# A change to a kernel

A Trainium2 kernel in raw Bass. Each change is traced through the code before it is run; then its result is given, and at the end why.

## The inputs

From the reference program:

~~~python
kernel_name = 'mk_macaron_d2_jaxref_r8_4c7148'
~~~

The reference program's inputs, by name, type and shape:

~~~text
L0_attn_x_bld: float32 [8, 512, 128]
L0_attn_Wq: float32 [128, 16, 64]
L0_attn_Wkv_down: float32 [128, 32]
L0_attn_Wk_up: float32 [32, 16, 64]
L0_attn_Wv_up: float32 [32, 16, 64]
L0_attn_Wout: float32 [16, 64, 128]
L0_ffn_W1: float32 [128, 512]
L0_ffn_b1: float32 [512]
L0_ffn_W2: float32 [512, 128]
L0_ffn_b2: float32 [128]
L1_attn_W_attn: float32 [128, 384]
L1_attn_W_proj: float32 [128, 128]
L1_ffn_w_gate: float32 [352, 128]
L1_ffn_w_up: float32 [352, 128]
L1_ffn_w_down: float32 [128, 352]
~~~

## The kernel

This version passes the check below. Parts that the changes do not touch are left out, as marked.

~~~python
from contextlib import ExitStack
import numpy as np
import concourse.bass as bass
from concourse import mybir
F32 = mybir.dt.float32
F32R = mybir.dt.float32r
BF16 = mybir.dt.bfloat16
U32 = mybir.dt.uint32
ALU = mybir.AluOpType
ACT = mybir.ActivationFunctionType
AX = mybir.AxisListType.X
P = 128
B, L, D = 8, 512, 128
# ... lines 14 to 17 left out
G = 4
# ... lines 19 to 21 left out
FI = 352
FT = (FI + P - 1) // P
FR = FI - (FT - 1) * P
BLK = 16
EPS = 1e-5
NEG = -1e30
ROWS = 96
UNITS = 10
PCOL = (0, 512, 1024, 896)
PW = 1280
DECAYED = ((0, 384), (512, PW))
NAT_PIECES = (((0, 3, 0),), ((0, 0, 0), (0, 2, 128)), ((1, 3, 0),), ((1, 0, 0), (1, 2, 128)),
              ((0, 1, 0), (1, 1, 256)))
# ... lines 35 to 41 stand in the diff
class Quant:
    def __init__(self, scale, inv, mg):
        self.scale, self.inv, self.mg = scale, inv, mg
class Neighbours:
    def __init__(self, prev, cur, next):
        self.prev, self.cur, self.next = prev, cur, next
class LayerSems:
    def __init__(self, sem, i):
# ... lines 50 to 55 left out
        self.tr = sem(f"l{i}_tr")
# ... lines 57 to 65 left out
class AttentionSems(LayerSems):
    def __init__(self, sem, i):
# ... lines 68 to 74 left out
        self.hi = sem(f"l{i}_hi")
# ... lines 76 to 99 left out
class Fp4Sems(LayerSems):
    def __init__(self, sem, i):
        LayerSems.__init__(self, sem, i)
        self.pq = sem(f"l{i}_pq")
        self.dq = sem(f"l{i}_dq")
# ... lines 105 to 122 left out
MID = Neighbours(cur=True, prev=True, next=True)
LAST = Neighbours(cur=True, prev=True, next=False)
DRAIN = Neighbours(cur=False, prev=True, next=False)
def target(kind, b, par, g, lag):
    s = g - lag
    if 0 <= s < NG:
        return (b, par, s) if kind.cur else None
# ... lines 130 to 136 stand in the diff
        body(i * 2, 0, MID)
# ... lines 138 to 143 stand in the diff
    if kind.next and (g, u) == (2, 0):
        found.append("turn")
    if kind.next and (g, u) == (3, 0) and latent:
        found.append("latent")
    if kind.next and (g, u) == (3, 1 if latent else UNITS - 1):
        found.append("values")
    if u == 2 and target(kind, 0, 0, g, 1):
# ... lines 151 to 153 left out
    if kind.prev and g == 3 and 4 <= u < 4 + NG:
        found.append("spread")
# ... lines 156 to 160 left out
def wait(eng, sem, count):
    if not (isinstance(count, int) and count <= 0):
        eng.wait_ge(sem, count)
def ln_raw(dve, k, s, b):
    if k.x_ready[s.layer] is not None:
# ... lines 166 to 169 left out
def ln_moments(dve, k, s, b):
# ... lines 171 to 176 left out
    dve.tensor_scalar(k.ve[:, :], k.mv[:, :, 1], EPS, None, ALU.add).then_inc(s.ve, 1)
def ln_stats(dve, k, s, b):
    ln_raw(dve, k, s, b)
    ln_moments(dve, k, s, b)
def ln_rstd(pool, k, s, b):
    pool.wait_ge(s.ve, b + 1)
    pool.tensor_tensor(k.rstd[:, :], k.ve[:, :], k.half_neg[:, :], ALU.pow).then_inc(s.rstd, 1)
def ln_apply(dve, k, s, b, free, tiles=range(T)):
    if tiles[0] == 0:
        dve.wait_ge(s.rstd, b + 1)
        wait(dve, free, b)
    for t in tiles:
        last = dve.tensor_scalar(k.nrm[:, t, :], k.x[:, b, t, :], k.mv[:, t, 0:1],
# ... lines 190 to 197 stand in the diff
        last = pe.transpose(dst[:, t * P:(t + 1) * P], src[:, t, :], k.ident[:, :])
    return last
def mlp_tensor(pe, k, s):
    def turn(b):
        pe.wait_ge(s.n, b + 1)
        wait(pe, s.nT, b)
        turn_tiles(pe, k, k.bank[4], k.nrm).then_inc(s.tr, 1)
    def body(b, more):
        pe.wait_ge(s.nT, b + 1)
        for c in range(C1):
            wait(pe, s.h, b * C1 + (c - 1))
            pe.matmul(k.bank[c % 2][:, :], k.w1[:, c * P:(c + 1) * P], k.nT[:, :],
                      start=True, stop=True).then_inc(s.hp, 1)
        if more:
            turn(b + 1)
        pe.wait_ge(s.h, b * C1 + C1)
        wait(pe, s.res, b)
        for t in range(T):
            for c in range(C1):
                last = pe.matmul(k.bank[5][:, t * P:(t + 1) * P], k.hT[:, c, t * P:(t + 1) * P],
                                 k.w2[:, c, :], start=(c == 0), stop=(c == C1 - 1))
        last.then_inc(s.y, 1)
    turn(0)
    body(0, True)
    with pe.Fori(1, B - 1) as b:
        body(b, True)
    body(B - 1, False)
def mlp_scalar(act, k, s):
    def turned(b):
        act.wait_ge(s.tr, b + 1)
        act.activation(k.nT[:, :], k.bank[4][:, :], ACT.Copy).then_inc(s.nT, 1)
    def body(b, more):
        for c in range(C1):
            act.wait_ge(s.hp, b * C1 + (c + 1))
            act.activation(k.hT[:, c, :], k.bank[c % 2][:, :], ACT.Relu,
                           bias=k.b1[:, c:c + 1]).then_inc(s.h, 1)
        if more:
            turned(b + 1)
    turned(0)
    body(0, True)
# ... lines 238 to 271 stand in the diff
    key_rows = ROWS + 2 if latent else ROWS + 2 * G
    free = [[], []]
    turn_of = [0]
    def spare():
        i = turn_of[0]
        turn_of[0] = 1 - i
        for sem, count in free[i]:
# ... lines 279 to 306 left out
    def maxima(b, par, g):
        i, out = spare()
        pe.wait_ge(s.nm, NG * b + (g + 1))
        for t in range(T):
            src = k.mm[:, t, ROWS:ROWS + 2 * G] if latent else k.mm[:, t, :]
            rows = 2 * G if latent else ROWS + 2 * G
            last = pe.transpose(out[0:rows, t * P:(t + 1) * P], src, k.ident[:, :])
        last.then_inc(s.mt, 1)
        free[i] = [(s.mr, NG * b + (g + 1))]
    def main(b, par, g, u):
# ... lines 317 to 330 left out
        first, more = MAIN_PIECES[u % 5][0][2], len(MAIN_PIECES[u % 5])
        step = MAIN_PIECES[u % 5][-1][2] - first
        if more == 1:
            diagonal, mask = out[:, first:first + P], k.mask_k[:, :]
        else:
            diagonal = out[:, :].rearrange("p (n c) -> p n c", c=P)[:, first // P::step // P, :]
            mask = k.mask_k[:, :].unsqueeze(1).to_broadcast([P, 2, P])
        last = pe.matmul(diagonal, k.ident_b[:, :], mask, start=False, stop=True)
        last.then_inc(s.main, 1)
    def sums(b, par, g, j):
# ... lines 341 to 347 left out
        for h in range(G):
            if latent:
                c0, c1 = (0, P) if j == 0 else (P, L)
                src = k.probs[:, g % 2, h, 0:P] if j == 0 else k.psum[:, g % 2, h, :]
                start, stop = g == 0 and j == 0, g == NG - 1 and j == 1
            else:
                c0, c1 = j * P, L
                src = k.probs[:, g % 2, h, PCOL[j]:PCOL[j] + L - j * P]
                start, stop = g == 0 and j == 0, g == NG - 1 and j == T - 1
            last = pe.matmul(k.bank[5][h * 32:(h + 1) * 32, c0:c1], k.dsel[:, g, :], src,
# ... lines 358 to 383 left out
    def project(b, par, g, what):
# ... lines 385 to 390 left out
        else:
            w, done, hi, lo = ((k.wq5, s.q, s.qh, s.ql) if what == "queries" else
# ... lines 393 to 395 left out
            free[i] = [(hi, NG * b + (g + 1)), (lo, NG * b + (g + 1))]
    def turn(b):
        i, out = spare()
        pe.wait_ge(s.n, b + 1)
        turn_tiles(pe, k, out, k.nrm).then_inc(s.tr, 1)
# ... lines 401 to 416 left out
    def spread(b, g):
        i, out = spare()
        if g == 0:
            pe.wait_ge(s.rd, NG * b + NG)
        pe.matmul(out[:, :], k.bsel[:, g, :], k.rden[:, :], start=True, stop=True)\
          .then_inc(s.bc, 1)
        free[i] = [(s.yn, NG * b + (g + 1))]
# ... lines 424 to 433 left out
    def body(b, par, kind):
        if kind is FIRST:
            left = [(s.ql, 2)] if latent else [(s.ql, 2), (s.kl, 2)]
        elif isinstance(b, int) and b == 1:
            left = [(s.mr, NG - 1), (s.ql, NG + 2)] if latent else [(s.v, 2), (s.ql, NG + 2)]
        else:
            left = [(s.yn, NG * b - NG) if not kind.cur else (s.ql, NG * b + 2),
                    (s.res, b - 1)]
        free[0], free[1], turn_of[0] = left, left, 0
        for g in range(NG):
            lag = [target(kind, b, par, g, n) for n in range(5)]
            ahead = target(kind, b, par, g, -2)
            for u in range(UNITS):
                if lag[0]:
                    natural(*lag[0], u)
                if lag[2]:
                    main(*lag[2], u)
                for job in jobs(kind, g, u, latent):
                    if job == "turn":
                        turn(b + 1)
                    elif job == "latent":
                        latent_rows(b + 1)
                    elif job == "values":
                        batch_values(b + 1)
                    elif job == "maxima":
                        maxima(*lag[1])
                    elif job == "spread":
                        spread(b - 1, u - 4)
                    elif job == "output":
                        output(b - 1, 1 - par)
                    else:
                        project(*ahead, job)
                if u % 2 == 1 and u < 2 * T:
                    if lag[3] and not latent:
                        sums(*lag[3], u // 2)
                    if lag[pv_lag]:
                        values(*lag[pv_lag], u // 2)
                if latent and u == UNITS - 2 and lag[3]:
                    sums(*lag[3], 0)
                    sums(*lag[3], 1)
# ... lines 474 to 480 left out
    for_batches(pe, body)
def att_scalar(act, k, s, latent):
# ... lines 483 to 497 left out
    def exps(b, par, g, u):
# ... lines 499 to 505 left out
        src = k.bank[2 + u % 2]
        h, j, _ = MAIN_PIECES[u % 5][0]
        head = 2 * (u // 5) + h
        if j == 2:
            act.activation(k.probs[:, g % 2, head:head + 2, PCOL[2]:],
                           src[:, :].rearrange("p (h c) -> p h c", h=2), ACT.Exp).then_inc(s.ex, 1)
        else:
            act.activation(k.probs[:, g % 2, head, PCOL[j]:PCOL[j] + 512], src[:, :], ACT.Exp)\
# ... lines 514 to 527 left out
    def turned(b):
        bank = spare()
        act.wait_ge(s.tr, b + 1)
# ... lines 531 to 544 left out
    def body(b, par, kind):
        turn_of[0] = 0
        for g in range(NG):
            lag = [target(kind, b, par, g, n) for n in range(5)]
            ahead = target(kind, b, par, g, -2)
            for u in range(UNITS):
                if lag[2]:
                    exps(*lag[2], u)
                for job in jobs(kind, g, u, latent):
                    if job == "turn":
                        turned(b + 1)
                    elif job == "latent":
                        latent_rows(b + 1, 1 - par)
                    elif job == "values":
                        batch_values(b + 1, 1 - par)
                    elif job == "maxima":
                        maxima(*lag[1])
                    elif job in ("queries", "keys"):
                        project(*ahead, job)
                    else:
                        spare()
                if u == UNITS - 2 and lag[pv_lag]:
                    pb, pp, pg = lag[pv_lag]
                    act.wait_ge(s.pv, NG * pb + (pg + 1))
                    act.activation(k.yT[:, pp, pg, :], k.bank[4][:, :], ACT.Copy).then_inc(s.yt, 1)
            if g == 2 and kind.prev:
                act.wait_ge(s.den, NG * b if latent else b)
                wait(act, s.rd, NG * b - NG)
                act.activation(k.den_sb[:, :], k.bank[5][:, :], ACT.Copy).then_inc(s.dsb, 1)
    turned(0)
    if latent:
        latent_rows(0, 0)
    batch_values(0, 0)
    for g in (0, 1):
# ... lines 579 to 585 stand in the diff
        turn_of[0] = 1 - i
        return k.bank[6 + i]
    def top(b, par, g, u):
        n = 4 * UNITS * b + (UNITS * g + u)
        dve.wait_ge(s.nat, n + 1)
        dve.memset(k.gate_dve[:, 1 + u:2 + u], 0.0)
        src = k.bank[u % 2]
        j = 2 * (u // 5)
        for h, i, c in NAT_PIECES[u % 5]:
            w = (i + 1) * P
            last = dve.tensor_tensor_reduce(
                src[:, c:c + w], src[:, c:c + w], k.mask_q[:, L - w:], -1.0, -NEG,
                ALU.add, ALU.min, k.nmax[:, g % 2, i, j + h:j + h + 1])
        last.then_inc(s.mx, 1)
    def split_top(b, par, g):
        dve.wait_ge(s.mx, 4 * UNITS * b + UNITS * (g + 1))
        wait(dve, s.mt, NG * b + g)
        hi, lo = k.mm[:, :, ROWS:ROWS + G], k.mm[:, :, ROWS + G:ROWS + 2 * G]
        dve.tensor_copy(hi.bitcast(F32R), k.nmax[:, g % 2, :, :]).then_inc(s.hi, 1)
        dve.wait_ge(s.hi, NG * b + (g + 1))
        dve.tensor_tensor(lo, k.nmax[:, g % 2, :, :], hi, ALU.subtract).then_inc(s.nm, 1)
    def project(b, par, g, what):
        bank = spare()
        if latent:
# ... lines 610 to 612 left out
            dve.tensor_tensor(k.qpair[:, c + 1, :], bank[:, :], k.qpair[:, c, :].bitcast(F32),
                              ALU.subtract).then_inc(s.ql, 1)
        elif what == "queries":
            dve.wait_ge(s.qh, NG * b + (g + 1))
            lo = k.qpair[32:64, g, :]
            dve.tensor_tensor(lo, bank[32:64, :], lo.bitcast(F32), ALU.subtract).then_inc(s.ql, 1)
        else:
            dve.wait_ge(s.kh, NG * b + (g + 1))
            lo = k.kst[64:96, g % 2, :]
            dve.tensor_tensor(lo, bank[64:96, :], lo.bitcast(F32), ALU.subtract).then_inc(s.kl, 1)
    def latent_rows(b, par):
        bank = spare()
        dve.wait_ge(s.kh, b + 1)
        lo = k.kst[64:96, par, :]
        dve.tensor_tensor(lo, bank[64:96, :], lo.bitcast(F32), ALU.subtract).then_inc(s.kl, 1)
    def inverse(b, n):
# ... lines 629 to 632 left out
        dve.reciprocal(k.rden[:, c:c + P], k.den_sb[:, c:c + P]).then_inc(s.rd, 1)
    def normalise(b, par, g):
# ... lines 635 to 638 left out
        dve.tensor_tensor(y, y, bank[:, :], ALU.mult).then_inc(s.yn, 1)
    def residual(b):
# ... lines 641 to 643 left out
        dve.tensor_tensor(xs, bank[:, :], xs, ALU.add).then_inc(s.res, 1)
    def body(b, par, kind):
        def follow(g, u):
            for job in jobs(kind, g, u, latent):
                if job == "latent":
                    latent_rows(b + 1, 1 - par)
                elif job == "spread":
                    normalise(b - 1, 1 - par, u - 4)
                elif job == "output":
                    residual(b - 1)
                elif job in ("queries", "keys"):
                    project(*target(kind, b, par, g, -2), job)
                else:
                    spare()
        turn_of[0] = 0
        for g in range(NG):
            dec = None if latent else target(kind, b, par, g, 3)
            for u in range(UNITS):
                if kind.cur:
                    top(b, par, g, u)
                if u > 0:
                    follow(g, u - 1)
                if g == 3 and kind.prev and u < NG:
                    inverse(b - 1, u)
                if dec and u in (4, 7):
                    decay(dve, k, s, dec, G - 1, G, s.dd, (DECAYED[u == 7],))
                if g == 0 and kind.next and u == 3:
                    ln_raw(dve, k, s, b + 1)
                if g == 0 and kind.next and u == 6:
                    ln_moments(dve, k, s, b + 1)
                if g == 1 and kind.next and u in (3, 6):
                    ln_apply(dve, k, s, b + 1, s.tr, (0, 1) if u == 3 else (2, 3))
            if kind.cur:
                split_top(b, par, g)
            follow(g, UNITS - 1)
    spare()
    if latent:
        latent_rows(0, 0)
    spare()
# ... lines 683 to 689 stand in the diff
        eng.wait_ge(s.ex, 4 * UNITS * b + UNITS * (g + 1))
        wait(eng, s.pv, NG * b + (g - 1))
    for h in range(h0, h1):
        for c0, c1 in pieces:
            last = eng.tensor_tensor(k.pdec[:, g % 2, h, c0:c1], k.probs[:, g % 2, h, c0:c1],
                                     k.decay[:, c0:c1], ALU.mult)
    if pieces[-1] == DECAYED[-1]:
        last.then_inc(done, 1)
def att_gpsimd(pool, k, s, latent):
    def mask_keys(b, par, g):
# ... lines 700 to 703 left out
        pool.tensor_tensor(k.gate_pool[:, g:g + 1], k.half_neg[:, 0:1], k.half_neg[:, 1:2],
                           ALU.mult)
        for j in range(G):
            last = pool.tensor_scalar(k.stack[0:ROWS, G * g + j, :],
                                      k.kst[0:ROWS, g % 2, :].bitcast(F32),
                                      k.hmask[0:ROWS, j:j + 1], 1.0, ALU.mult, ALU.mult)
        last.then_inc(s.kz, 1)
    def sum_tiles(b, par, g):
# ... lines 712 to 715 left out
        pool.tensor_tensor(out, p[:, :, P:L], p[:, :, PCOL[1]:PCOL[1] + 3 * P], ALU.add)\
            .then_inc(s.ps, 1)
        pool.wait_ge(s.ps, n + 1)
        pool.tensor_tensor(out[:, :, P:], out[:, :, P:], p[:, :, PCOL[2]:PCOL[2] + 2 * P], ALU.add)\
            .then_inc(s.ps, 1)
        pool.wait_ge(s.ps, n + 2)
        pool.tensor_tensor(out[:, :, 2 * P:], out[:, :, 2 * P:], p[:, :, PCOL[3]:PCOL[3] + P],
                           ALU.add).then_inc(s.ps, 1)
    def body(b, par, kind):
        for g in range(NG):
            if g == 1 and kind.next:
                ln_rstd(pool, k, s, b + 1)
            if latent:
                at = target(kind, b, par, g, 3)
                if at:
                    sum_tiles(*at)
            else:
                dec = target(kind, b, par, g, 3)
                if dec:
                    decay(pool, k, s, dec, 0, G - 1, s.dc, DECAYED)
                ahead = target(kind, b, par, g, -2)
                if ahead:
                    mask_keys(*ahead)
    ln_rstd(pool, k, s, 0)
    if not latent:
        mask_keys(0, 0, 0)
        mask_keys(0, 0, 1)
    for_batches(pool, body)
def att_sync(sp, k, s):
    def project(b, par, g):
        c, heads = 2 * (g % 2), slice(G * g, G * g + G)
        sp.wait_ge(s.qh, NG * b + (g + 1))
        for r in (0, 64):
            sp.dma_start(k.stack[r:r + LD, heads, :].bitcast(F32), k.qpair[:, c, :].bitcast(F32))\
# ... lines 750 to 753 left out
    def body(b, par, kind):
        for g in range(NG):
            rows = target(kind, b, par, g, 1)
            if rows:
                rb, _, rg = rows
                sp.wait_ge(s.mr, NG * rb + (rg + 1))
                sp.dma_start(k.stack[ROWS:ROWS + 2, G * rg:G * rg + G, :].bitcast(F32),
                             k.mrow[:, rg % 2, :].bitcast(F32)).then_inc(s.mst[rg % 2], 16)
            ahead = target(kind, b, par, g, -2)
            if ahead:
                project(*ahead)
    project(0, 0, 0)
    project(0, 0, 1)
    for_batches(sp, body)
def unit_of(b, pair, more):
    return 3 * b + 1 + (0 if pair == 0 else 2 if more else 1)
def fp4_tensor(pe, k, s):
    def turn(b, unit):
        pe.wait_ge(s.pq, 3 * unit + 3)
        wait(pe, s.nT, b)
        turn_tiles(pe, k, k.bank[7], k.xq).then_inc(s.tr, 1)
# ... lines 775 to 781 left out
    def down(b, pair, more, between=None):
        pe.wait_ge(s.pq, 3 * unit_of(b, pair, more) + 3)
        for t in range(2):
            for c in range(FT):
                w = P if c < FT - 1 else FR
# ... lines 787 to 789 left out
        if between is not None:
            between()
        for t in range(2):
# ... lines 793 to 796 left out
            for c in range(FT):
                w = P if c < FT - 1 else FR
                last = pe.matmul(k.bank[6][:, n * P:(n + 1) * P], k.hqT[0:w, t, c, :],
                                 k.wdn[0:w, c, :], start=(c == 0), stop=(c == FT - 1))
            last.then_inc(s.dn, 1)
    def body(b, more, first=False):
        pe.wait_ge(s.nT, b + 1)
        for t in (0, 1):
            gate_up(b, t)
        if not first:
            down(b - 1, 1, True)
        for t in (2, 3):
            gate_up(b, t)
        down(b, 0, more)
        if more:
            turn(b + 1, 3 * b + 2)
    turn(0, 0)
    body(0, True, True)
    with pe.Fori(1, B - 1) as b:
        body(b, True)
    body(B - 1, False)
    down(B - 1, 1, False)
def fp4_scalar(act, k, s):
    def turned(b):
        act.wait_ge(s.tr, b + 1)
# ... lines 822 to 827 left out
    def copy_h(b, t):
# ... lines 829 to 831 left out
        act.activation(k.hqT[0:FR, t % 2, FT - 1, :], bank[0:FR, (FT - 1) * P:FT * P], ACT.Copy)
        act.activation(k.hqT[:, t % 2, 0:FT - 1, :].rearrange("p c t -> p (c t)"),
                       bank[:, 0:(FT - 1) * P], ACT.Copy).then_inc(s.hT, 1)
    def body(b, more, first=False):
        for t in (0, 1):
            gate(b, t)
        if not first:
            for t in (2, 3):
                copy_h(b - 1, t)
        for t in (2, 3):
            gate(b, t)
        for t in (0, 1):
            copy_h(b, t)
        if more:
            turned(b + 1)
    turned(0)
    body(0, True, True)
    with act.Fori(1, B - 1) as b:
        body(b, True)
# ... lines 851 to 873 stand in the diff
        for t in range(2):
            last = dve.tensor_tensor(k.h[:, pair, t, :], k.sg[:, t, :],
                                     k.bank[2 * t + 1][:, 0:FI], ALU.mult)
        last.then_inc(s.hm, 1)
        dve.wait_ge(s.hm, 2 * b + (pair + 1))
        h = k.h[:, pair, :, :].rearrange("p t (n c) -> p (t n) c", c=BLK)
        quantise(unit_of(b, pair, more), h, h, k.hquant[pair])
    def norm(b, unit, before):
        dve.wait_ge(s.n, b + 1)
        wait(dve, s.pq, 3 * (before + 1))
        quantise(unit, k.nrm[:, :, :].rearrange("p t (n c) -> p (t n) c", c=BLK), k.xn,
                 k.xquant)
    def residual(b):
        dve.wait_ge(s.dn, T * b + T)
        xs = k.x[:, b, :, :].rearrange("p t d -> p (t d)")
        dve.scalar_tensor_tensor(xs, k.bank[6][:, :], 0.5, xs, ALU.mult, ALU.add).then_inc(s.res, 1)
    def body(b, more, first=False):
        if more:
            ln_stats(dve, k, s, b + 1)
        tiles(b, 0, more)
        if more:
            ln_apply(dve, k, s, b + 1, s.stat)
            norm(b + 1, 3 * b + 2, 0 if first else 3 * b - 1)
        if not first:
            residual(b - 1)
        tiles(b, 1, more)
    norm(0, 0, -1)
    body(0, True, True)
# ... lines 902 to 907 stand in the diff
        n = 3 * unit
        nb = xn.shape[1]
        pool.wait_ge(s.dq, SCALE_STEPS * unit + SCALE_STEPS)
        pool.tensor_tensor(xn, xn, q.mg, ALU.add).then_inc(s.pq, 1)
        pool.wait_ge(s.pq, n + 1)
        pool.tensor_tensor(xn, xn, q.mg, ALU.subtract).then_inc(s.pq, 1)
        pool.wait_ge(s.pq, n + 2)
        pool.tensor_tensor(out, xn, q.scale.unsqueeze(2).to_broadcast([P, nb, BLK]), ALU.mult)\
            .then_inc(s.pq, 1)
    def tiles(b, pair, more):
        h = k.h[:, pair, :, :].rearrange("p t (n c) -> p (t n) c", c=BLK)
        round_to_grid(unit_of(b, pair, more), h, k.hquant[pair], h)
    def norm(b, unit):
        wait(pool, s.tr, b)
        round_to_grid(unit, k.xn, k.xquant,
                      k.xq[:, :, :].rearrange("p t (n c) -> p (t n) c", c=BLK))
    def body(b, more):
        if more:
            ln_rstd(pool, k, s, b + 1)
        tiles(b, 0, more)
        if more:
            norm(b + 1, 3 * b + 2)
        tiles(b, 1, more)
    ln_rstd(pool, k, s, 0)
    norm(0, 0)
    body(0, True)
    with pool.Fori(1, B - 1) as b:
        body(b, True)
    body(B - 1, False)
def build(nc, a, layers=6):
    ctx = ExitStack()
    with ctx:
        k = Buffers()
        def sb(name, shape, dt=F32):
            return ctx.enter_context(nc.sbuf_tensor(name, shape, dt))
        def sem(name):
            return ctx.enter_context(nc.semaphore(name))
        k.bank = [ctx.enter_context(nc.psum_tensor(f"bank{i}", [P, 512], F32)) for i in range(8)]
        k.x = sb("x", [P, B, T, D])
# ... lines 947 to 968 left out
        k.wdn = sb("wdn", [P, FT, D])
# ... lines 970 to 991 left out
        def cutter(flat):
            at = [0]
            def cut(*shape):
                n = int(np.prod(shape))
                v = flat[:, at[0]:at[0] + n]
                at[0] += n
# ... lines 998 to 1003 left out
        cut = cutter(k.arena)
        k.hT = cut(C1, L)
        k.sg, k.h = cut(2, FI), cut(2, 2, FI)
        k.hqT = cut(2, FT, P)
        k.xq = cut(T, D)
        def quant_buffers(n):
            nb = n // BLK
            return Quant(scale=cut(nb), inv=cut(nb), mg=cut(n).rearrange("p (n c) -> p n c", c=BLK))
        k.hquant = [quant_buffers(2 * FI), quant_buffers(2 * FI)]
        k.xquant = quant_buffers(T * D)
        k.xn = cut(T * D).rearrange("p (n c) -> p n c", c=BLK)
        flat = k.probs[:, :, :, :].rearrange("p a h c -> p (a h c)")
        cut = cutter(flat)
# ... lines 1017 to 1020 left out
        cut = cutter(k.yT[:, :, :, :].rearrange("p a g t -> p (a g t)"))
        wattn, hm4 = cut(3 * D), cut(4, G)
        w4 = k.arena[:, 8 * 1024:8 * 1024 + WCOLS]
        cut = cutter(k.arena[:, 2 * 1024:])
        wn, wc1, wc2 = cut(WCOLS), cut(WCOLS), cut(WCOLS)
        wscale, winv = cut(WCOLS // BLK), cut(WCOLS // BLK)
        kinds = (MlpSems, AttentionSems, MlpSems, Fp4Sems, AttentionSems, Fp4Sems)[:layers]
        S = [kinds[i](sem, i) for i in range(layers)]
        k.x_ready = [None] + [s.res for s in S[:-1]]
        ld_x0, ld_x, ld_mlp, ld_att, ld_w4, ld_l4 = (
# ... lines 1031 to 1037 stand in the diff
        x_dram = a["L0_attn_x_bld"].rearrange("b (t p) d -> b p t d", p=P)
        out_dram = a["out"].rearrange("b (t p) d -> b p t d", p=P)
        @block.sync
        def _(sp):
            def load(dst, src, done):
                sp.dma_start(dst, src).then_inc(done, 16)
            load(k.x[:, 0, :, :], x_dram[0], ld_x0)
# ... lines 1045 to 1048 left out
            load(k.b2[:, :], a["L0_ffn_b2"].rearrange("(o n) -> o n", o=1).to_broadcast([P, D]), ld_mlp)
            for b in range(1, B):
# ... lines 1051 to 1060 left out
            gate = w4[:, 0:FT * P].rearrange("p (c n) -> p c n", c=FT)
            up = w4[:, FT * P:2 * FT * P].rearrange("p (c n) -> p c n", c=FT)
            for w, n in ((gate, "L1_ffn_w_gate"), (up, "L1_ffn_w_up")):
                load(w[:, 0:FT - 1, :], a[n][0:(FT - 1) * P, :].rearrange("(c p) n -> p c n", p=P), ld_w4)
                load(w[0:FR, FT - 1, :], a[n][(FT - 1) * P:FI, :], ld_w4)
            load(w4[:, 2 * FT * P:], a["L1_ffn_w_down"], ld_w4)
# ... lines 1067 to 1072 left out
            if layers > 1:
                att_sync(sp, k, S[1])
            if layers > 4:
# ... lines 1076 to 1079 left out
            for b in range(B):
                sp.wait_ge(S[-1].res, b + 1)
                sp.dma_start(out_dram[b], k.x[:, b, :, :]).then_inc(stored, 16)
            sp.wait_ge(stored, 16 * B)
        @block.gpsimd
        def _(pool):
# ... lines 1086 to 1097 left out
            pool.memset(w4, 0.0).then_inc(zeroed, 1)
# ... lines 1099 to 1101 left out
            def selectors():
# ... lines 1103 to 1106 left out
                pool.affine_select(out=last, in_=last, compare_op=ALU.is_ge,
                                   fill=NEG, base=0, pattern=[[-1, P]], channel_multiplier=1)\
                    .then_inc(picked, 1)
                pool.affine_select(out=k.mask_k[:, :], in_=k.mask_k[:, :], compare_op=ALU.is_ge,
# ... lines 1111 to 1119 left out
                pool.affine_select(out=hm4, in_=hm4, compare_op=ALU.is_ge, fill=0.0, base=0,
                                   pattern=[[-32, 4], [-HD2, G]], channel_multiplier=1)\
                    .then_inc(by_pool, 1)
                pool.wait_ge(by_pool, 1)
                pool.affine_select(out=hm4, in_=hm4, compare_op=ALU.is_ge, fill=0.0, base=HD2 - 1,
                                   pattern=[[32, 4], [HD2, G]], channel_multiplier=-1)\
                    .then_inc(by_pool, 1)
                pool.wait_ge(ld_mlp, 64)
                pool.tensor_scalar(k.b2[:, :], k.b2[:, :], 0.5, 1.0, ALU.mult, ALU.mult)\
                    .then_inc(by_pool, 1)
                pool.wait_ge(by_pool, 3)
            mlp_gpsimd(pool, k, S[0], selectors)
            if layers > 1:
                att_gpsimd(pool, k, S[1], True)
            if layers > 2:
                pool.wait_ge(S[1].res, B)
                pool.memset(pat[0:2 * G, :, :], 0.0).then_inc(by_pool, 1)
                for half in range(2):
                    pool.wait_ge(by_pool, 4 + half)
                    done = by_pool if half == 0 else made
                    pool.affine_select(out=pat[0:2 * G, :, :], in_=pat[0:2 * G, :, :],
                                       compare_op=ALU.not_equal, fill=1.0, base=-G * half,
                                       pattern=[[-1, G], [0, L]], channel_multiplier=1).then_inc(done, 1)
                mlp_gpsimd(pool, k, S[2])
            if layers > 3:
                fp4_gpsimd(pool, k, S[3])
            if layers > 4:
                pool.wait_ge(S[3].res, B)
                pool.memset(k.pdec[:, :, :, 384:512], 0.0).then_inc(by_pool, 1)
                att_gpsimd(pool, k, S[4], False)
            if layers > 5:
                pool.wait_ge(S[4].res, B)
                fp4_gpsimd(pool, k, S[5])
        @block.scalar
        def _(act):
            act.wait_ge(ld_mlp, 64)
            mlp_scalar(act, k, S[0])
            if layers > 1:
                act.wait_ge(pe_w, 1)
                for i in range(2):
                    act.activation(wqT[:, 4 * i:4 * i + 4, :].rearrange("p n d -> p (n d)"),
                                   k.bank[i][:, :], ACT.Copy)
                act.wait_ge(pe_w, 2)
                act.activation(wkT.rearrange("p n c -> p (n c)"), k.bank[2][:, 0:256], ACT.Copy)
                act.activation(wvT.rearrange("p n c -> p (n c)"), k.bank[2][:, 256:512], ACT.Copy)\
                   .then_inc(act_w, 1)
                act.wait_ge(ld_l4, 16 * (3 + H))
                for i in range(3):
                    act.activation(k.wq5[:, :, i, :], wattn[:, 0:D].rearrange("p (g c) -> p g c", g=NG),
                                   ACT.Copy, scale=float(HD2) ** -0.5)
                    act.activation(k.wk5[:, :, i, :],
                                   wattn[:, D:2 * D].rearrange("p (g c) -> p g c", g=NG), ACT.Copy)
                act.wait_ge(pe_w, 3)
                for g in range(NG):
                    for odd in range(2):
                        act.activation(k.wqk[:, g, :, :].rearrange("p c (n o) -> p o n c", o=2)[:, odd],
                                       k.bank[3 - 2 * odd][:, g * 2 * LD:(g + 1) * 2 * LD]
                                       .rearrange("p (n c) -> p n c", n=2),
                                       ACT.Copy, scale=float(HD) ** -0.5)
                act.activation(k.wvo[:, :, :].rearrange("p g d -> p (g d)"), k.bank[0][:, :], ACT.Copy)\
                   .then_inc(act_w, 1)
                att_scalar(act, k, S[1], True)
            if layers > 2:
                mlp_scalar(act, k, S[2])
            if layers > 3:
                act.wait_ge(w4t, 1)
                for i in range(2):
                    act.activation(k.wgu[:, i, :], k.bank[i][:, 0:FI], ACT.Copy)
                act.activation(k.wdn[0:FR, FT - 1, :], k.bank[2][0:FR, (FT - 1) * P:FT * P], ACT.Copy)
                act.activation(k.wdn[:, 0:FT - 1, :].rearrange("p c n -> p (c n)"),
                               k.bank[2][:, 0:(FT - 1) * P], ACT.Copy).then_inc(act_w, 1)
                fp4_scalar(act, k, S[3])
            if layers > 4:
                att_scalar(act, k, S[4], False)
            if layers > 5:
                fp4_scalar(act, k, S[5])
# ... lines 1196 to 1249 stand in the diff
            pe.wait_ge(made, 1)
            pe.wait_ge(ld_mlp, 64)
            mlp_tensor(pe, k, S[0])
            if layers > 1:
                pe.wait_ge(S[0].res, B)
                pe.wait_ge(ld_att, 16 * 8)
# ... lines 1256 to 1259 left out
                last.then_inc(pe_w, 1)
# ... lines 1261 to 1264 left out
                last.then_inc(pe_w, 1)
                pe.wait_ge(act_w, 1)
                for h in range(H):
                    rows = slice((h % 2) * HD, (h % 2 + 1) * HD)
                    pe.matmul(k.bank[3 - 2 * (h % 2)][:, h // 2 * LD:(h // 2 + 1) * LD],
                              wqT[rows, h // 2, :], wkT[rows, h // 2, :], start=True, stop=True)
                for h in range(H):
                    rows = slice((h % 2) * HD, (h % 2 + 1) * HD)
                    j, g = h % G, h // G
                    last = pe.matmul(k.bank[0][j * LD:(j + 1) * LD, g * D:(g + 1) * D],
                                     wvT[rows, h // 2, :], wout[rows, h // 2, :], start=True, stop=True)
                last.then_inc(pe_w, 1)
                pe.wait_ge(act_w, 2)
                att_tensor(pe, k, S[1], True)
            if layers > 2:
                pe.wait_ge(S[1].res, B)
# ... lines 1281 to 1287 stand in the diff
                        pe.transpose(k.bank[i][:, c * P:c * P + w],
                                     w4[0:w, (FT * i + c) * P:(FT * i + c + 1) * P], k.ident[0:w, 0:w])
                for c in range(FT):
                    w = P if c < FT - 1 else FR
                    last = pe.transpose(k.bank[2][0:w, c * P:(c + 1) * P],
                                        w4[:, 2 * FT * P + c * P:2 * FT * P + c * P + w], k.ident[:, :])
                last.then_inc(w4t, 1)
                pe.wait_ge(act_w, 3)
                fp4_tensor(pe, k, S[3])
            if layers > 4:
                pe.wait_ge(S[3].res, B)
                pe.wait_ge(placed, 64)
                att_tensor(pe, k, S[4], False)
            if layers > 5:
                pe.wait_ge(S[4].res, B)
# ... lines 1303 to 1306 left out
def kernel(**inputs):
# ... lines 1308 to 1318 left out
    aps["out"] = nc.dram_tensor("out_x", (B, L, D), F32, kind="ExternalOutput").ap()
# ... lines 1320 to 1322 left out
~~~

## The check

Each version is built for the chip and then run in the instruction-level simulator with its race detector on. The run must end, and the outputs must be finite and agree with the reference within bounds. A version can fail by a data race, a semaphore race, a deadlock, NaN or inf, wrong values, a read of memory that it has not written, or a refusal by the build. The simulator fills memory that was never written with NaN and refuses most reads of bytes that still belong to an earlier tile.

## Change 1, to the kernel above

~~~diff
--- before.py
+++ after.py
@@ -35,7 +35,8 @@
 MAIN_PIECES = (((0, 0, 0),), ((1, 0, 0),), ((0, 1, 0), (0, 3, 384)), ((1, 1, 0), (1, 3, 384)),
                ((0, 2, 0), (1, 2, 256)))
 MAGIC = 1.5 * 2.0 ** 22
-SCALE_STEPS = 6
+SCALE_STEPS = 12
+WEIGHT_STEPS = 3 * 2 * 17
 WCOLS = 2 * FT * P + FI
 class Buffers:
     pass
@@ -130,7 +131,7 @@
     if s < 0:
         return (b - 1, 1 - par, s + NG) if kind.prev else None
     return (b + 1, 1 - par, s - NG) if kind.next else None
-def for_batches(eng, body):
+def for_batches(eng, body, then=None):
     body(0, 0, FIRST)
     body(1, 1, MID)
     with eng.Fori(1, B // 2 - 1) as i:
@@ -138,6 +139,8 @@
         body(i * 2 + 1, 1, MID)
     body(B - 2, 0, MID)
     body(B - 1, 1, LAST)
+    if then is not None:
+        then()
     body(B, 0, DRAIN)
 def jobs(kind, g, u, latent):
     found = []
@@ -190,8 +193,10 @@
                                  k.rstd[:, t:t + 1], ALU.subtract, ALU.mult)
     if tiles[-1] == T - 1:
         last.then_inc(s.n, 1)
-def ln_start(dve, k, s):
+def ln_start(dve, k, s, before=None):
     ln_stats(dve, k, s, 0)
+    if before is not None:
+        dve.wait_ge(before.tr, B)
     ln_apply(dve, k, s, 0, s.tr)
 def turn_tiles(pe, k, dst, src):
     for t in range(T):
@@ -238,34 +243,42 @@
     with act.Fori(1, B - 1) as b:
         body(b, True)
     body(B - 1, False)
-def mlp_vector(dve, k, s, aside=None):
-    def body(b, more):
+def mlp_vector(dve, k, s, then, asides=()):
+    def body(b, more, later):
         if more:
-            ln_stats(dve, k, s, b + 1)
             ln_apply(dve, k, s, b + 1, s.tr)
+        if later:
+            ln_stats(dve, k, s, b + 2)
+        if not more:
+            then()
         dve.wait_ge(s.y, b + 1)
         dve.wait_ge(s.xb, b + 1)
         xs = k.x[:, b, :, :].rearrange("p t d -> p (t d)")
         dve.scalar_tensor_tensor(xs, k.bank[5][:, :], 0.5, xs, ALU.mult, ALU.add).then_inc(s.res, 1)
-    body(0, True)
-    if aside is not None:
-        aside()
-    with dve.Fori(1, B - 1) as b:
-        body(b, True)
-    body(B - 1, False)
+    ln_stats(dve, k, s, 1)
+    for b in range(1 + len(asides)):
+        body(b, True, True)
+        if b < len(asides):
+            asides[b]()
+    with dve.Fori(1 + len(asides), B - 2) as b:
+        body(b, True, True)
+    body(B - 2, True, False)
+    body(B - 1, False, False)
 def mlp_gpsimd(pool, k, s, aside=None):
-    def body(b, more):
-        if more:
-            ln_rstd(pool, k, s, b + 1)
+    def body(b, later):
+        if later:
+            ln_rstd(pool, k, s, b + 2)
         pool.wait_ge(s.n, b + 1)
         pool.tensor_tensor(k.x[:, b, :, :], k.x[:, b, :, :],
                            k.b2[:, :].unsqueeze(1).to_broadcast([P, T, D]), ALU.add).then_inc(s.xb, 1)
     ln_rstd(pool, k, s, 0)
+    ln_rstd(pool, k, s, 1)
+    body(0, True)
     if aside is not None:
         aside()
-    body(0, True)
-    with pool.Fori(1, B - 1) as b:
+    with pool.Fori(1, B - 2) as b:
         body(b, True)
+    body(B - 2, False)
     body(B - 1, False)
 def att_tensor(pe, k, s, latent):
     pv_lag = 3 if latent else 4
@@ -579,7 +592,7 @@
         for job in ("queries",) if latent else ("queries", "keys"):
             project(0, 0, g, job)
     for_batches(act, body)
-def att_vector(dve, k, s, latent):
+def att_vector(dve, k, s, latent, then):
     turn_of = [0]
     def spare():
         i = turn_of[0]
@@ -683,7 +696,7 @@
     for g in (0, 1):
         for job in ("queries",) if latent else ("queries", "keys"):
             project(0, 0, g, job)
-    for_batches(dve, body)
+    for_batches(dve, body, then)
 def decay(eng, k, s, at, h0, h1, done, pieces):
     b, par, g = at
     if pieces[0] == DECAYED[0]:
@@ -851,23 +864,34 @@
     body(B - 1, False)
     for t in (T - 2, T - 1):
         copy_h(B - 1, t)
-def fp4_vector(dve, k, s):
+def fp4_vector(dve, k, s, then=None):
     def quantise(unit, src, xn, q):
         nb = src.shape[1]
+        halves = tuple(enumerate((slice(0, nb // 2), slice(nb // 2, nb))))
         n = SCALE_STEPS * unit
-        dve.tensor_reduce(q.scale, src, AX, ALU.max, apply_absolute_value=True).then_inc(s.dq, 1)
-        dve.wait_ge(s.dq, n + 1)
-        dve.tensor_scalar(q.scale, q.scale, 1.0 / 6.0, 1e-12, ALU.mult, ALU.max).then_inc(s.dq, 1)
-        dve.wait_ge(s.dq, n + 2)
-        dve.reciprocal(q.inv, q.scale).then_inc(s.dq, 1)
-        dve.wait_ge(s.dq, n + 3)
-        dve.tensor_tensor(xn, src, q.inv.unsqueeze(2).to_broadcast([P, nb, BLK]), ALU.mult)\
-           .then_inc(s.dq, 1)
-        dve.wait_ge(s.dq, n + 4)
-        dve.tensor_scalar(q.mg.bitcast(U32), xn.bitcast(U32), 0x7F800000, None, ALU.bitwise_and)\
-           .then_inc(s.dq, 1)
-        dve.wait_ge(s.dq, n + 5)
-        dve.tensor_scalar(q.mg, q.mg, 1.0, MAGIC, ALU.max, ALU.mult).then_inc(s.dq, 1)
+        for h, i in halves:
+            dve.tensor_reduce(q.scale[:, i], src[:, i, :], AX, ALU.max, apply_absolute_value=True)\
+               .then_inc(s.dq, 1)
+        for h, i in halves:
+            dve.wait_ge(s.dq, n + (h + 1))
+            dve.tensor_scalar(q.scale[:, i], q.scale[:, i], 1.0 / 6.0, 1e-12, ALU.mult, ALU.max)\
+               .then_inc(s.dq, 1)
+        for h, i in halves:
+            dve.wait_ge(s.dq, n + (h + 3))
+            dve.reciprocal(q.inv[:, i], q.scale[:, i]).then_inc(s.dq, 1)
+        for h, i in halves:
+            dve.wait_ge(s.dq, n + (h + 5))
+            dve.tensor_tensor(xn[:, i, :], src[:, i, :],
+                              q.inv[:, i].unsqueeze(2).to_broadcast([P, nb // 2, BLK]), ALU.mult)\
+               .then_inc(s.dq, 1)
+        for h, i in halves:
+            dve.wait_ge(s.dq, n + (h + 7))
+            dve.tensor_scalar(q.mg[:, i, :].bitcast(U32), xn[:, i, :].bitcast(U32), 0x7F800000, None,
+                              ALU.bitwise_and).then_inc(s.dq, 1)
+        for h, i in halves:
+            dve.wait_ge(s.dq, n + (h + 9))
+            dve.tensor_scalar(q.mg[:, i, :], q.mg[:, i, :], 1.0, MAGIC, ALU.max, ALU.mult)\
+               .then_inc(s.dq, 1)
     def tiles(b, pair, more):
         dve.wait_ge(s.sg, T * b + 2 * (pair + 1))
         wait(dve, s.ht, T * b + 2 * (pair - 1))
@@ -902,6 +926,8 @@
     with dve.Fori(1, B - 1) as b:
         body(b, True)
     body(B - 1, False)
+    if then is not None:
+        then()
     residual(B - 1)
 def fp4_gpsimd(pool, k, s):
     def round_to_grid(unit, xn, q, out):
@@ -1031,7 +1057,7 @@
             sem(n) for n in ("ld_x0", "ld_x", "ld_mlp", "ld_att", "ld_w4", "ld_l4"))
         zeroed, made, picked, by_pool, placed, hmade = (
             sem(n) for n in ("zeroed", "made", "picked", "by_pool", "placed", "hmade"))
-        pe_w, act_w, dve_w, w4q, w4t = (sem(n) for n in ("pe_w", "act_w", "dve_w", "w4q", "w4t"))
+        pe_w, act_w, dve_w, w4t = (sem(n) for n in ("pe_w", "act_w", "dve_w", "w4t"))
         stored = sem("stored")
         k.loaded, k.hmade = ld_x0, hmade
         block = ctx.enter_context(nc.Block())
@@ -1196,54 +1222,73 @@
         @block.vector
         def _(dve):
             links = [0]
-            def link(ins):
-                links[0] += 1
-                ins.then_inc(dve_w, 1)
-                dve.wait_ge(dve_w, links[0])
-            def quantise_weights():
-                dve.wait_ge(ld_w4, 80)
+            def each(parts, step):
+                for i in parts:
+                    if links[0] >= 2:
+                        dve.wait_ge(dve_w, links[0] - 1)
+                    step(i).then_inc(dve_w, 1)
+                    links[0] += 1
+            def quantise_weights(part):
+                if part == 0:
+                    dve.wait_ge(ld_w4, 80)
+                lo, hi = ((0, FT * P), (FT * P, 2 * FT * P), (2 * FT * P, WCOLS))[part]
+                mid = (lo + hi) // 2
+                halves = (slice(lo, mid), slice(mid, hi))
+                blocks = (slice(lo // BLK, mid // BLK), slice(mid // BLK, hi // BLK))
                 v = w4.rearrange("p (n c) -> p n c", c=BLK)
-                nb = WCOLS // BLK
-                w_n = wn.rearrange("p (n c) -> p n c", c=BLK)
-                link(dve.tensor_reduce(wscale, v, AX, ALU.max, apply_absolute_value=True))
-                link(dve.tensor_scalar(wscale, wscale, 1.0 / 6.0, 1e-12, ALU.mult, ALU.max))
-                link(dve.reciprocal(winv, wscale))
-                link(dve.tensor_tensor(w_n, v, winv.unsqueeze(2).to_broadcast([P, nb, BLK]), ALU.mult))
-                dve.tensor_scalar(w4, wn, 0.0, 2.0, ALU.is_ge, ALU.mult)
-                link(dve.tensor_scalar(wn.bitcast(U32), wn.bitcast(U32), 0x7FFFFFFF, None, ALU.bitwise_and))
-                dve.tensor_scalar(wc1, wn, 0.25, None, ALU.is_gt)
-                link(dve.tensor_scalar(wc2, wn, 2.5, None, ALU.is_gt))
-                for mid in (0.75, 1.25, 1.75):
-                    link(dve.scalar_tensor_tensor(wc1, wn, mid, wc1, ALU.is_gt, ALU.add))
-                link(dve.scalar_tensor_tensor(wc2, wn, 3.5, wc2, ALU.is_gt, ALU.add))
-                link(dve.tensor_scalar(wn, wn, 5.0, 2.0, ALU.is_gt, ALU.mult))
-                link(dve.scalar_tensor_tensor(wc1, wc1, 0.5, wc2, ALU.mult, ALU.add))
-                link(dve.tensor_tensor(wc1, wc1, wn, ALU.add))
-                link(dve.scalar_tensor_tensor(wc1, w4, 1.0, wc1, ALU.subtract, ALU.mult))
-                dve.tensor_tensor(v, wc1.rearrange("p (n c) -> p n c", c=BLK),
-                                  wscale.unsqueeze(2).to_broadcast([P, nb, BLK]), ALU.mult)\
-                   .then_inc(w4q, 1)
+                w_n, w_c = (w.rearrange("p (n c) -> p n c", c=BLK) for w in (wn, wc1))
+                def spread(scales, i):
+                    return scales[:, i].unsqueeze(2).to_broadcast([P, i.stop - i.start, BLK])
+                each(blocks, lambda i: dve.tensor_reduce(wscale[:, i], v[:, i, :], AX, ALU.max,
+                                                         apply_absolute_value=True))
+                each(blocks, lambda i: dve.tensor_scalar(wscale[:, i], wscale[:, i], 1.0 / 6.0, 1e-12,
+                                                         ALU.mult, ALU.max))
+                each(blocks, lambda i: dve.reciprocal(winv[:, i], wscale[:, i]))
+                each(blocks, lambda i: dve.tensor_tensor(w_n[:, i, :], v[:, i, :], spread(winv, i),
+                                                         ALU.mult))
+                each(halves, lambda i: dve.tensor_scalar(w4[:, i], wn[:, i], 0.0, 2.0,
+                                                         ALU.is_ge, ALU.mult))
+                each(halves, lambda i: dve.tensor_scalar(wn[:, i].bitcast(U32), wn[:, i].bitcast(U32),
+                                                         0x7FFFFFFF, None, ALU.bitwise_and))
+                each(halves, lambda i: dve.tensor_scalar(wc1[:, i], wn[:, i], 0.25, None, ALU.is_gt))
+                for at in (0.75, 1.25, 1.75):
+                    each(halves, lambda i: dve.scalar_tensor_tensor(wc1[:, i], wn[:, i], at, wc1[:, i],
+                                                                    ALU.is_gt, ALU.add))
+                each(halves, lambda i: dve.tensor_scalar(wc2[:, i], wn[:, i], 2.5, None, ALU.is_gt))
+                each(halves, lambda i: dve.scalar_tensor_tensor(wc2[:, i], wn[:, i], 3.5, wc2[:, i],
+                                                                ALU.is_gt, ALU.add))
+                each(halves, lambda i: dve.tensor_scalar(wn[:, i], wn[:, i], 5.0, 2.0,
+                                                         ALU.is_gt, ALU.mult))
+                each(halves, lambda i: dve.scalar_tensor_tensor(wc1[:, i], wc1[:, i], 0.5, wc2[:, i],
+                                                                ALU.mult, ALU.add))
+                each(halves, lambda i: dve.tensor_tensor(wc1[:, i], wc1[:, i], wn[:, i], ALU.add))
+                each(halves, lambda i: dve.scalar_tensor_tensor(wc1[:, i], w4[:, i], 1.0, wc1[:, i],
+                                                                ALU.subtract, ALU.mult))
+                each(blocks, lambda i: dve.tensor_tensor(v[:, i, :], w_c[:, i, :], spread(wscale, i),
+                                                         ALU.mult))
+            def head_rows():
                 dve.wait_ge(by_pool, 2)
                 dve.tensor_reduce(k.hmask[:, :], hm4.rearrange("p a h -> p h a"), AX, ALU.max)\
                    .then_inc(hmade, 1)
+            def after(i):
+                def start():
+                    if i + 1 < layers:
+                        ln_start(dve, k, S[i + 1], S[i] if i in (0, 1, 2, 4) else None)
+                return start
             dve.wait_ge(ld_x0, 16)
             ln_start(dve, k, S[0])
             dve.wait_ge(ld_x, 16 * (B - 1))
-            mlp_vector(dve, k, S[0], quantise_weights)
+            parts = [lambda part=part: quantise_weights(part) for part in range(3)]
+            mlp_vector(dve, k, S[0], after(0), parts + [head_rows])
             if layers > 1:
-                ln_start(dve, k, S[1])
-                att_vector(dve, k, S[1], True)
+                att_vector(dve, k, S[1], True, after(1))
             if layers > 2:
-                ln_start(dve, k, S[2])
-                mlp_vector(dve, k, S[2])
+                mlp_vector(dve, k, S[2], after(2))
             if layers > 3:
-                ln_start(dve, k, S[3])
-                fp4_vector(dve, k, S[3])
+                fp4_vector(dve, k, S[3], after(3))
             if layers > 4:
-                ln_start(dve, k, S[4])
-                att_vector(dve, k, S[4], False)
+                att_vector(dve, k, S[4], False, after(4))
             if layers > 5:
-                ln_start(dve, k, S[5])
                 fp4_vector(dve, k, S[5])
         @block.tensor
         def _(pe):
@@ -1281,7 +1326,7 @@
                 mlp_tensor(pe, k, S[2])
             if layers > 3:
                 pe.wait_ge(S[2].res, B)
-                pe.wait_ge(w4q, 1)
+                pe.wait_ge(dve_w, WEIGHT_STEPS)
                 for i in range(2):
                     for c in range(FT):
                         w = P if c < FT - 1 else FR
~~~

### Trace

1. The hunks, in order.
 - `SCALE_STEPS` 6 to 12; new `WEIGHT_STEPS = 102`.
 - `for_batches` gains `then`, called between `body(B - 1, 1, LAST)` and the DRAIN body.
 - `ln_start` gains `before`, a wait on `before.tr` for B.
 - `mlp_vector`: stats run two batches ahead; `then()` runs before the last residual; asides go after the first bodies.
 - `mlp_gpsimd`: rstd two ahead, aside after `body(0)`.
 - `att_vector` passes `then` on.
 - `fp4_vector.quantise` is split in halves, 12 increments of `s.dq`; `then` before the last residual.
 - `w4q` is removed; the weights are quantised in three parts with `each` on `dve_w`; `head_rows` and `after` are new.
 - PE waits `dve_w >= WEIGHT_STEPS`.

2. `quantise` counts. Six stages of two halves give 12 increments, equal to `SCALE_STEPS`. Stage 2 half h waits n+h+1, which is stage 1 half h done. Stage 3 waits n+h+3, stage 4 n+h+5, stage 5 n+h+7, stage 6 n+h+9. Half h of stage s is number 2(s-1)+h+1, so every wait names its own predecessor. GpSimd waits 12*unit+12. Sizes: 2*352/16 = 44 blocks, half 22; 512/16 = 32, half 16. Both are even, so `nb // 2` matches. For the first stage, overwriting `q.scale` follows GpSimd's earlier read: `norm` waits `s.pq` for 3*(before+1), and tiles wait on lines partly unseen and unchanged. Closed.

3. `each` counts. Stages per part: reduce, scale, reciprocal, mult, w4 sign, abs, wc1, three mids, wc2, wc2 add, wn, wc1 combine, wc1+wn, wc1*w4, v. That is 17, times 2 halves times 3 parts = 102 = `WEIGHT_STEPS`. Before issuing instruction number links+1 the wait is links-1, so all but the immediately preceding one are done. The predecessor in the same half is two back, thus covered.
 Is the preceding instruction, of the other half, ever in conflict? Columns are disjoint if halves in elements and in blocks agree. Part 0: lo 0, hi 384, mid 192; blocks 0:12, 12:24. Part 1: 384 to 768, mid 576, blocks 24:36, 36:48. Part 2: 768 to 1120, mid 944; 944/16 = 59, blocks 48:59, 59:70. All exact. Completion increments of one in-order engine come in order, so count links-1 means the first links-1. Between parts, columns differ as well. Closed.

4. Late-bound closure: `at` in the lambda is used inside the same `each` call, so the value is current. `mid` is an int and is not shadowed now. `part=part` binds by default.

5. Loads and arena. Part 0 waits `ld_w4` 80 once, for all weights. wn, wc1, wc2 lie at arena columns 2048 up to 5408, w4 at 8192 to 9312. `k.hT = cut(C1, L)` begins at 0. Is hT, used by MLP 0, overlapping 2048? C1 is in omitted lines, and the former code also ran the quantising during MLP 0 from after `body(0)`. Timing now spans the bodies 0 to 2, then head_rows after body 3; still within MLP 0. w4 must survive until layer 3: same as before. Does the attention layer 1 use the arena? It did after quantising before as well.

6. `mlp_vector` loops. B = 8, asides 4: bodies 0 to 3 with asides, then b = 4. `range(1 + len(asides))` is 0..4, with stats b+2 up to 6. Fori(5, 6) gives b = 5, stats 7. body(6, True, False) applies 7. body(7) runs `then`. For S[2] without asides: body 0, Fori(1,6), 6, 7. Before it, stats(1) runs. Stats 0..7 all covered.
 A single-trip Fori(5, 6) is legal in form; lines elsewhere use Fori(1, 3).

7. Does stats(b+2) overwrite `mv`, `ve` while still in use? `ln_apply(b+1)` reads `k.mv` and `k.rstd`, then `ln_stats(b+2)` writes `k.mv` on DVE. Same-engine WAR: ln_raw begins with `x_ready` waits and bn-type steps on omitted lines, with moments after waiting. DVE completes in order, so the wait that moments makes on the bn-type steps, issued after the apply, covers the apply's reads. Formerly the order was stats(b+1) after apply(b) too, with the residual between. `ve` write for b+2: was it read by GpSimd rstd(b+1)? apply(b+1) waits `s.rstd >= b+2`, so yes. rstd(b+2) on GpSimd overwrites `k.rstd`: it waits only `s.ve >= b+3`. `ve(b+2)` is incremented by DVE in ln_moments, issued after apply(b+1) which reads `k.rstd`. Does ve's completion imply apply's completion? In-order completion on the DVE covers it, as it did before.
 At the start: `ln_start` does stats(0), apply(0), then stats(1). Same order.

8. `mlp_gpsimd`: rstd 0, rstd 1, body(0, later) does rstd 2 first, then waits `s.n >= 1`. rstd(2) needs ve 3, from DVE's stats(2), issued in body 0 after apply(1). apply(1) needs `s.tr >= 1` (PE turn 0) and rstd 2 done: available. apply(1) does not need xb. Then DVE waits `s.y`, `s.xb >= 1`: GpSimd supplies it after rstd 2. Does the x add of b run while stats reads x[b]? x[b] add waits `s.n >= b+1`, after apply(b). Fine. Body(5) rstd 7; 6, 7 none. Body b=6 via body(B-2, False). Good.
 PE: turn(b+1) waits `s.n` and needs `nT`; no dependence on residual b. Fine.
 The aside `selectors` now follows body(0), and PE's `pe.wait_ge(made, 1)` precedes MLP 0's tensor work. If `made` is incremented in the aside, body(0)'s rstd(2) would wait on apply(1), on `s.tr`, on PE, on `made`: a cycle.

9. Who increments `made`? The printed lines show `selectors` using `picked`, `by_pool`; the identity must be ready for PE. Lines 1086 to 1097 and 1099 to 1101, before `def selectors`, are omitted and include set-up with `zeroed`. Layer 2 code says `pool.wait_ge(by_pool, 4 + half)` with `done = ... made` for layer 2, so `made` is a running count. The ident feeds the first transpose, and line 1098 `memset(w4)` precedes the aside. `picked` is used for the masks within selectors. Nothing printed puts `made` 1 inside the aside. `head_rows` waits `by_pool` 2 after DVE body(3), after selectors. b2: scaled by 0.5 inside `selectors`!

10. Tracing that: `pool.tensor_scalar(k.b2[:, :], k.b2[:, :], 0.5, 1.0, ALU.mult, ALU.mult)` sits in `selectors`, followed by `pool.wait_ge(by_pool, 3)`. Formerly the aside came before `body(0, True)`; now `body(0, True)` comes first and adds `k.b2` to x[0]. So batch 0 takes the unscaled bias, and also no `ld_mlp` wait precedes on GpSimd in printed lines (the wait `pool.wait_ge(ld_mlp, 64)` is inside `selectors` too). Is it ordered otherwise? body(0) waits `s.n >= 1`, and rstd(2) needs PE's `s.tr` after PE's own `ld_mlp` 64; apply(1) waits `s.tr >= 1`, which follows `pe.wait_ge(ld_mlp, 64)`. So the load is transitively ordered.

11. Is the read against the later write ordered? Both on GpSimd, and `pool.wait_ge(by_pool, 1)` stands between them, on an `affine_select` issued after the read: no race evident. The read of unscaled b2 is deterministic. x[0] then gains b2 in place of b2/2; the residual adds 0.5*y. An error of 0.5*b2 in batch 0, unless b2 is zero in the inputs, which are not printed. A bias drawn as zeros would hide it.

12. Remaining: `then` in attention waits `S[1].tr >= B`; the last turn (batch 7) was done long before. ln_start of the next layer waits `x_ready` res 1, done. `half` of `ln_rstd` in GpSimd for the next layer comes after its own loop; DVE waits there while GpSimd finishes sum_tiles DRAIN, which needs PE/ACT work; PE's DRAIN needs DVE's residual(b-1) only in the DRAIN body. GpSimd's DRAIN `sum_tiles` needs exps of batch 7, whose `main` needs DVE split_top already issued. In layer 1 gpsimd's `wait_ge(S[1].res, B)` precedes mlp_gpsimd for S[2], and its rstd(0) then waits for S[1].res = 8, while DVE's `then()` waits rstd in `ln_apply(0)` before the DRAIN body issues residual(7).

13. That is a cycle. DVE in `after(1)`: `ln_start(dve, k, S[2], S[1])`, `dve.wait_ge(s.rstd, 1)` on S[2]. GpSimd: `if layers > 2: pool.wait_ge(S[1].res, B)`, unchanged, before `mlp_gpsimd(pool, k, S[2])`. S[1].res reaches 8 only from `residual(7)`, in the DRAIN body after `then()`. The same holds for `S[3].res` and `S[4].res`. GpSimd never issues rstd(0) of layer 2.

14. Ranking: the cycle holds on every schedule and the run never ends, so no output is compared; the b2 ordering would be met only afterwards as a value fault. The forecast is a hang at the change from layer 1 to layer 2.

Verdict before the run: it deadlocks (chance of passing: 4 in 100).

### Result

The version deadlocked.

~~~text
DeadlockException: Deadlock detected!
simulate(): machine quiescent with 32 timeline(s) still parked — deadlock:
  core 0 I-11639: parked on SemWait { wait: SyncWait { sync_type: semaphore, id: 135, ant_name: Some("l1_rd"), wait_mode: sem_ge_imm, wait_value: Some(32), wait_reg: None }, receive_overhead_ns: 29 }
  core 0 I-2487: parked on SemWait { wait: SyncWait { sync_type: semaphore, id: 158, ant_name: Some("l2_tr"), wait_mode: sem_ge_imm, wait_value: Some(1), wait_reg: None }, receive_overhead_ns: 8 }
[cut]
~~~

## Trying a fix

Step 13 found it. The parked wait for `l1_rd` at 32 matches PE's `spread` of batch 7, lacking DVE's DRAIN `inverse`. The `l2_tr` wait at 1 matches ACT's `turned(0)`; the message is cut there. Step 10's unscaled `k.b2` is mended too.

~~~diff
--- before.py
+++ after.py
@@ -272,9 +272,8 @@
         pool.tensor_tensor(k.x[:, b, :, :], k.x[:, b, :, :],
                            k.b2[:, :].unsqueeze(1).to_broadcast([P, T, D]), ALU.add).then_inc(s.xb, 1)
-    ln_rstd(pool, k, s, 0)
     ln_rstd(pool, k, s, 1)
-    body(0, True)
     if aside is not None:
         aside()
+    body(0, True)
     with pool.Fori(1, B - 2) as b:
         body(b, True)
@@ -709,5 +708,5 @@
     if pieces[-1] == DECAYED[-1]:
         last.then_inc(done, 1)
-def att_gpsimd(pool, k, s, latent):
+def att_gpsimd(pool, k, s, latent, then):
     def mask_keys(b, par, g):
         if isinstance(b, int) and b == 0:
@@ -750,9 +749,8 @@
                 if ahead:
                     mask_keys(*ahead)
-    ln_rstd(pool, k, s, 0)
     if not latent:
         mask_keys(0, 0, 0)
         mask_keys(0, 0, 1)
-    for_batches(pool, body)
+    for_batches(pool, body, then)
 def att_sync(sp, k, s):
     def project(b, par, g):
@@ -955,5 +953,4 @@
             norm(b + 1, 3 * b + 2)
         tiles(b, 1, more)
-    ln_rstd(pool, k, s, 0)
     norm(0, 0)
     body(0, True)
@@ -1155,7 +1152,12 @@
                     .then_inc(by_pool, 1)
                 pool.wait_ge(by_pool, 3)
+            def first_rstd(i):
+                if i < layers:
+                    ln_rstd(pool, k, S[i], 0)
+            first_rstd(0)
             mlp_gpsimd(pool, k, S[0], selectors)
             if layers > 1:
-                att_gpsimd(pool, k, S[1], True)
+                first_rstd(1)
+                att_gpsimd(pool, k, S[1], True, lambda: first_rstd(2))
             if layers > 2:
                 pool.wait_ge(S[1].res, B)
@@ -1169,9 +1171,11 @@
                 mlp_gpsimd(pool, k, S[2])
             if layers > 3:
+                first_rstd(3)
                 fp4_gpsimd(pool, k, S[3])
+                first_rstd(4)
             if layers > 4:
                 pool.wait_ge(S[3].res, B)
                 pool.memset(k.pdec[:, :, :, 384:512], 0.0).then_inc(by_pool, 1)
-                att_gpsimd(pool, k, S[4], False)
+                att_gpsimd(pool, k, S[4], False, lambda: first_rstd(5))
             if layers > 5:
                 pool.wait_ge(S[4].res, B)
~~~

GpSimd now issues each next layer's first `rstd` before waiting for the old layer's last `res`. In attention it comes before DRAIN: in layer 4, GpSimd's last `decay` needs PE values that need DVE's own DRAIN decay. Each layer still makes eight increments. The aside again scales `k.b2` before batch 0 reads it. Remaining risks are buffer sharing in left-out lines and faults in layers 2 to 5 that the hang hid. Chance of passing: 84 in 100.

The patched version passed the check.

The run confirms that the patch cures the hang and that outputs are within bounds; it was not run on a chip. No run tests a hunk alone. In the forecast, "each next layer's" holds for layers 2, 4 and 5; layers 1 and 3 have no such printed wait. The PE link to DVE's `decay` rests on left-out lines. GpSimd's DRAIN now waits for `ln_start`'s statistics, and `body(0, True)` for all of `selectors`; moving only the `k.b2` scaling might do.

## Why change 1 failed

The rule comes from the code: a wait never ends when its only producer stands behind another engine's wait whose own producer, directly or through further waits, stands behind the first. Before the change, `ln_start` for the next layer ran after `att_vector` or `fp4_vector` had issued its last residual, so GpSimd's wait on that layer's `res` could end first.

A chip would hang too, since the semaphore waits are unsatisfiable; not run there.

The trace in hindsight. The verdict before the run was right, and step 13 decided it, with the cycle begun in step 12. Step 12 errs on one point: "PE's DRAIN needs DVE's residual(b-1) only in the DRAIN body". The printed wait there is `(s.res, b - 1)` = 7, met by `residual(6)`, which body(7) issues; the eighth count is asked by `pe.wait_ge(S[1].res, B)` after the loop. The `x_ready` remark there and the `made` question of step 9 rested on left-out lines. PE reaching layer 1's DRAIN settles that `made` did not block layer 0. Step 10's second fault, `k.b2` read unscaled by batch 0, was not reached by a comparison; the patched version does not have it, as `aside()` precedes `body(0, True)` again. The trace missed the likely layer 4 `decay` cycle, which no run showed.

To carry over. When a prologue that waits is moved ahead of other work on its engine, such as the last residual here, list on every engine the waits that need that work, directly or through another engine, and check that none stands before an instruction the moved prologue waits for.
